# Runtime-indexed operands on the scalar and tensor engines: an index tile, two short register-indexed loops before phase A, and their semaphore counts

A Trainium2 kernel in raw Bass, reviewed for correctness before it was run.

## The reference

~~~python
import numpy as np
import jax
import jax.numpy as jnp
def _softmax(x, axis=-1):
    return jax.nn.softmax(x, axis=axis)
def _gelu(x):
    return jax.nn.gelu(x, approximate=True)
def _silu(x):
    return jax.nn.silu(x)
def _sigmoid(x):
    return jax.nn.sigmoid(x)
def _layernorm(x, axis=-1, eps=1e-05):
    m = jnp.mean(x, axis=axis, keepdims=True)
    v = jnp.var(x, axis=axis, keepdims=True)
    return (x - m) / jnp.sqrt(v + eps)
def _scatter_add(tgt, idx, src, axis=0):
    return tgt.at[idx].add(src)
def _segment_sum(src, seg, n):
    return jax.ops.segment_sum(src, seg, n)
kernel_name = 'mk_flamingo_gated_d2_seqx_r8_33f818'
def setup_inputs(seed: int=0):
    np.random.seed(seed)
    _w = jnp.asarray
    def _rec_inputs():
        import jax
        import jax.numpy as jnp
        _rk = jax.random.key(seed)
        x = -0.0005207 + 1.001 * jax.random.normal(jax.random.fold_in(_rk, 1), (64, 64, 128), jnp.float32)
        _lenS = 64 - jax.random.randint(jax.random.fold_in(_rk, 7), (64,), 0, max(1, 64 // 4) + 1, jnp.int32)
        _lenS2 = 64 - jax.random.randint(jax.random.fold_in(_rk, 8), (64,), 0, max(1, 64 // 4) + 1, jnp.int32)
        _ctx_1024P = jax.random.normal(jax.random.fold_in(_rk, 11), (64, 16, 128), jnp.float32)
        _ctx_1024c = jax.random.dirichlet(jax.random.fold_in(_rk, 511), 0.3 * jnp.ones((16,), jnp.float32), (64, 64))
        _ctx_1024t = jnp.einsum('bsk,bkd->bsd', _ctx_1024c, _ctx_1024P)
        _ctx_1024t = _ctx_1024t * jax.lax.rsqrt(jnp.mean(jnp.square(_ctx_1024t)) + 1e-12) * 0.953939
        ctx_1024 = -0.000514642 + 1.00011 * (_ctx_1024t + 0.3 * jax.random.normal(jax.random.fold_in(_rk, 611), (64, 64, 128), jnp.float32))
        _g = jax.random.normal(jax.random.fold_in(_rk, 9001), (2, 2), jnp.float32)
        _g = jnp.sign(_g) * jnp.maximum(jnp.abs(_g), 1.0) + (_g == 0) * 1.0
        g_xattn = _g[0]
        g_ffn = _g[1]
        return (x, ctx_1024, g_xattn, g_ffn)
    x, ctx_1024, g_xattn, g_ffn = _rec_inputs()
    def _L0_xattn_setup():
        import jax, jax.numpy as jnp
        import numpy as np
        D_MODEL = 128
        FFN = 512
        E = 8
        K = 2
        B, S = (4, 64)
        key = jax.random.key(seed)
        ks = jax.random.split(key, 8)
        scale_in = 1.0 / np.sqrt(D_MODEL)
        scale_ffn = 1.0 / np.sqrt(FFN)
        return {'x': jax.random.normal(ks[0], (B, S, D_MODEL), jnp.float32), 'context': jax.random.normal(ks[1], (B, S, D_MODEL), jnp.float32), 'Wg': jax.random.normal(ks[2], (D_MODEL, E), jnp.float32) * scale_in, 'bg': jnp.zeros((E,), jnp.float32), 'W1': jax.random.normal(ks[3], (E, D_MODEL, FFN), jnp.float32) * scale_in, 'b1': jnp.zeros((E, FFN), jnp.float32), 'W2': jax.random.normal(ks[4], (E, FFN, D_MODEL), jnp.float32) * scale_ffn, 'b2': jnp.zeros((E, D_MODEL), jnp.float32)}
    _L0_xattn_all = _L0_xattn_setup()
    _L0_xattn_in = {k: v for k, v in _L0_xattn_all.items() if k in ('Wg', 'bg', 'W1', 'b1', 'W2', 'b2')}
    del _L0_xattn_all
    def _L0_ffn_setup():
        import jax, jax.numpy as jnp
        import numpy as np
        E = 32
        H = 128
        I = 64
        G = 8
        TKG = 4
        TOPK = 8
        NSH = 2
        SCALE = 2.5
        key = jax.random.key(seed)
        ks = jax.random.split(key, 10)
        s = 0.02
        return {'hidden_states': jax.random.normal(ks[0], (2, 128, H), jnp.float32), 'gate_w': jax.random.normal(ks[1], (E, H), jnp.float32) * s, 'gate_bias': jax.random.normal(ks[2], (E,), jnp.float32) * s, 'w_gate': jax.random.normal(ks[3], (E, I, H), jnp.float32) * s, 'w_up': jax.random.normal(ks[4], (E, I, H), jnp.float32) * s, 'w_down': jax.random.normal(ks[5], (E, H, I), jnp.float32) * s, 'sh_gate': jax.random.normal(ks[6], (I * NSH, H), jnp.float32) * s, 'sh_up': jax.random.normal(ks[7], (I * NSH, H), jnp.float32) * s, 'sh_down': jax.random.normal(ks[8], (H, I * NSH), jnp.float32) * s}
    _L0_ffn_all = _L0_ffn_setup()
    _L0_ffn_in = {k: v for k, v in _L0_ffn_all.items() if k in ('gate_w', 'gate_bias', 'w_gate', 'w_up', 'w_down', 'sh_gate', 'sh_up', 'sh_down')}
    del _L0_ffn_all
    def _L1_xattn_setup():
        import jax, jax.numpy as jnp
        import numpy as np
        D_MODEL = 128
        N_HEADS = 16
        D_K = D_MODEL // N_HEADS
        key = jax.random.key(seed)
        ks = jax.random.split(key, 11)
        B, L, S = (2, 256, 256)
        scale = 1.0 / np.sqrt(D_MODEL)
        return {'x_q': jax.random.normal(ks[0], (B, L, D_MODEL), jnp.float32), 'x_k': jax.random.normal(ks[1], (B, S, D_MODEL), jnp.float32), 'x_v': jax.random.normal(ks[2], (B, S, D_MODEL), jnp.float32), 'W_Q': jax.random.normal(ks[3], (D_MODEL, D_MODEL), jnp.float32) * scale, 'b_Q': jax.random.normal(ks[4], (D_MODEL,), jnp.float32) * 0.01, 'W_K': jax.random.normal(ks[5], (D_MODEL, D_MODEL), jnp.float32) * scale, 'b_K': jax.random.normal(ks[6], (D_MODEL,), jnp.float32) * 0.01, 'W_V': jax.random.normal(ks[7], (D_MODEL, D_MODEL), jnp.float32) * scale, 'b_V': jax.random.normal(ks[8], (D_MODEL,), jnp.float32) * 0.01, 'W_O': jax.random.normal(ks[9], (D_MODEL, D_MODEL), jnp.float32) * scale, 'b_O': jax.random.normal(ks[10], (D_MODEL,), jnp.float32) * 0.01}
    _L1_xattn_all = _L1_xattn_setup()
    _L1_xattn_in = {k: v for k, v in _L1_xattn_all.items() if k in ('W_Q', 'b_Q', 'W_K', 'b_K', 'W_V', 'b_V', 'W_O', 'b_O')}
    del _L1_xattn_all
    def _L1_ffn_setup():
        import jax, jax.numpy as jnp
        import numpy as np
        EMB = 128
        FF = 4 * EMB
        def _ternary(w):
            scale = jnp.maximum(jnp.mean(jnp.abs(w)), 1e-08)
            w_t = jnp.clip(jnp.round(w / scale), -1.0, 1.0)
            return w + jax.lax.stop_gradient(w_t - w)
        key = jax.random.key(seed)
        kx, k1, k2, kb1, kb2 = jax.random.split(key, 5)
        x = jax.random.normal(kx, (4, 256, EMB), dtype=jnp.float32)
        lim1 = 1.0 / np.sqrt(EMB)
        lim2 = 1.0 / np.sqrt(FF)
        W1 = jax.random.uniform(k1, (FF, EMB), jnp.float32, -lim1, lim1)
        b1 = jax.random.uniform(kb1, (FF,), jnp.float32, -lim1, lim1)
        W2 = jax.random.uniform(k2, (EMB, FF), jnp.float32, -lim2, lim2)
        b2 = jax.random.uniform(kb2, (EMB,), jnp.float32, -lim2, lim2)
        return {'x': x, 'W1': W1, 'b1': b1, 'W2': W2, 'b2': b2}
    _L1_ffn_all = _L1_ffn_setup()
    _L1_ffn_in = {k: v for k, v in _L1_ffn_all.items() if k in ('W1', 'b1', 'W2', 'b2')}
    del _L1_ffn_all
    return {'x': x, 'ctx_1024': ctx_1024, 'g_xattn': g_xattn, 'g_ffn': g_ffn, 'L0_xattn_Wg': _L0_xattn_in['Wg'], 'L0_xattn_bg': _L0_xattn_in['bg'], 'L0_xattn_W1': _L0_xattn_in['W1'], 'L0_xattn_b1': _L0_xattn_in['b1'], 'L0_xattn_W2': _L0_xattn_in['W2'], 'L0_xattn_b2': _L0_xattn_in['b2'], 'L0_ffn_gate_w': _L0_ffn_in['gate_w'], 'L0_ffn_gate_bias': _L0_ffn_in['gate_bias'], 'L0_ffn_w_gate': _L0_ffn_in['w_gate'], 'L0_ffn_w_up': _L0_ffn_in['w_up'], 'L0_ffn_w_down': _L0_ffn_in['w_down'], 'L0_ffn_sh_gate': _L0_ffn_in['sh_gate'], 'L0_ffn_sh_up': _L0_ffn_in['sh_up'], 'L0_ffn_sh_down': _L0_ffn_in['sh_down'], 'L1_xattn_W_Q': _L1_xattn_in['W_Q'], 'L1_xattn_b_Q': _L1_xattn_in['b_Q'], 'L1_xattn_W_K': _L1_xattn_in['W_K'], 'L1_xattn_b_K': _L1_xattn_in['b_K'], 'L1_xattn_W_V': _L1_xattn_in['W_V'], 'L1_xattn_b_V': _L1_xattn_in['b_V'], 'L1_xattn_W_O': _L1_xattn_in['W_O'], 'L1_xattn_b_O': _L1_xattn_in['b_O'], 'L1_ffn_W1': _L1_ffn_in['W1'], 'L1_ffn_b1': _L1_ffn_in['b1'], 'L1_ffn_W2': _L1_ffn_in['W2'], 'L1_ffn_b2': _L1_ffn_in['b2']}
def reference(x, ctx_1024, g_xattn, g_ffn, L0_xattn_Wg, L0_xattn_bg, L0_xattn_W1, L0_xattn_b1, L0_xattn_W2, L0_xattn_b2, L0_ffn_gate_w, L0_ffn_gate_bias, L0_ffn_w_gate, L0_ffn_w_up, L0_ffn_w_down, L0_ffn_sh_gate, L0_ffn_sh_up, L0_ffn_sh_down, L1_xattn_W_Q, L1_xattn_b_Q, L1_xattn_W_K, L1_xattn_b_K, L1_xattn_W_V, L1_xattn_b_V, L1_xattn_W_O, L1_xattn_b_O, L1_ffn_W1, L1_ffn_b1, L1_ffn_W2, L1_ffn_b2):
    import jax
    import jax.numpy as jnp
    def _L0_xattn_ref(x, context, Wg, bg, W1, b1, W2, b2):
        import jax, jax.numpy as jnp
        import numpy as np
        D_MODEL = 128
        FFN = 512
        E = 8
        K = 2
        B, S = (4, 64)
        logits = jnp.einsum('bsd,de->bse', context, Wg) + bg
        scores_topk, idx_topk = jax.lax.top_k(logits, K)
        weights = jax.nn.softmax(scores_topk, axis=-1)
        combine = jnp.sum(jax.nn.one_hot(idx_topk, E, dtype=weights.dtype) * weights[..., None], axis=-2)
        h = jax.nn.relu(jnp.einsum('bsd,edf->bsef', x, W1) + b1)
        y = jnp.einsum('bsef,efd->bsed', h, W2) + b2
        out = jnp.einsum('bsed,bse->bsd', y, combine)
        return out
    def _L0_ffn_ref(hidden_states, gate_w, gate_bias, w_gate, w_up, w_down, sh_gate, sh_up, sh_down):
        import jax, jax.numpy as jnp
        import numpy as np
        E = 32
        H = 128
        I = 64
        G = 8
        TKG = 4
        TOPK = 8
        NSH = 2
        SCALE = 2.5
        B, S, Hd = hidden_states.shape
        h = hidden_states.reshape(-1, Hd)
        logits = h.astype(jnp.float32) @ gate_w.T
        scores = jax.nn.sigmoid(logits)
        sc = scores + gate_bias
        grp = sc.reshape(-1, G, E // G)
        group_scores = jax.lax.top_k(grp, 2)[0].sum(-1)
        gidx = jax.lax.top_k(group_scores, TKG)[1]
        gmask = jnp.sum(jax.nn.one_hot(gidx, G, dtype=sc.dtype), axis=1)
        smask = jnp.repeat(gmask, E // G, axis=1)
        masked = jnp.where(smask > 0, sc, jnp.zeros_like(sc))
        tki = jax.lax.top_k(masked, TOPK)[1]
        tkw = jnp.take_along_axis(scores, tki, axis=1)
        tkw = tkw / (tkw.sum(-1, keepdims=True) + 1e-20)
        tkw = tkw * SCALE
        combine = (jax.nn.one_hot(tki, E, dtype=tkw.dtype) * tkw[..., None]).sum(1)
        g = jax.nn.silu(jnp.einsum('th,eih->tei', h, w_gate))
        u = jnp.einsum('th,eih->tei', h, w_up)
        routed = jnp.einsum('tei,ehi->th', g * u * combine[:, :, None], w_down)
        sg = jax.nn.silu(h @ sh_gate.T)
        shared = sg * (h @ sh_up.T) @ sh_down.T
        return (routed + shared).reshape(B, S, Hd)
    def _L1_xattn_ref(x_q, x_k, x_v, W_Q, b_Q, W_K, b_K, W_V, b_V, W_O, b_O):
        import jax, jax.numpy as jnp
        import numpy as np
        D_MODEL = 128
        N_HEADS = 16
        D_K = D_MODEL // N_HEADS
        B, L, _ = x_q.shape
        S = x_k.shape[1]
        H, dk = (N_HEADS, D_K)
        Q = (x_q @ W_Q + b_Q).reshape(B, L, H, dk).transpose(0, 2, 1, 3)
        K = (x_k @ W_K + b_K).reshape(B, S, H, dk).transpose(0, 2, 1, 3)
        V = (x_v @ W_V + b_V).reshape(B, S, H, dk).transpose(0, 2, 1, 3)
        scores = jnp.einsum('bhld,bhsd->bhls', Q, K) / jnp.sqrt(jnp.float32(dk))
        attn = jax.nn.softmax(scores, axis=-1)
        ctx = jnp.einsum('bhls,bhsd->bhld', attn, V)
        ctx = ctx.transpose(0, 2, 1, 3).reshape(B, L, H * dk)
        out = ctx @ W_O + b_O
        return out
    def _L1_ffn_ref(x, W1, b1, W2, b2):
        import jax, jax.numpy as jnp
        import numpy as np
        EMB = 128
        FF = 4 * EMB
        def _ternary(w):
            scale = jnp.maximum(jnp.mean(jnp.abs(w)), 1e-08)
            w_t = jnp.clip(jnp.round(w / scale), -1.0, 1.0)
            return w + jax.lax.stop_gradient(w_t - w)
        h = jnp.einsum('bsd,fd->bsf', x, _ternary(W1)) + b1
        h = jax.nn.gelu(h, approximate=False)
        out = jnp.einsum('bsf,df->bsd', h, _ternary(W2)) + b2
        return out
    x = x + jnp.tanh(g_xattn[0]) * _L0_xattn_ref(_layernorm(x, axis=-1), ctx_1024, L0_xattn_Wg, L0_xattn_bg, L0_xattn_W1, L0_xattn_b1, L0_xattn_W2, L0_xattn_b2)
    x = x + jnp.tanh(g_ffn[0]) * _L0_ffn_ref(_layernorm(x, axis=-1), L0_ffn_gate_w, L0_ffn_gate_bias, L0_ffn_w_gate, L0_ffn_w_up, L0_ffn_w_down, L0_ffn_sh_gate, L0_ffn_sh_up, L0_ffn_sh_down)
    x = x + jnp.tanh(g_xattn[1]) * _L1_xattn_ref(_layernorm(x, axis=-1), ctx_1024, ctx_1024, L1_xattn_W_Q, L1_xattn_b_Q, L1_xattn_W_K, L1_xattn_b_K, L1_xattn_W_V, L1_xattn_b_V, L1_xattn_W_O, L1_xattn_b_O)
    x = x + jnp.tanh(g_ffn[1]) * _L1_ffn_ref(_layernorm(x, axis=-1), L1_ffn_W1, L1_ffn_b1, L1_ffn_W2, L1_ffn_b2)
    return x
_drawn_inputs = setup_inputs
def setup_inputs(seed=0):
    import zlib
    import numpy as np
    out = dict(_drawn_inputs(seed))
    spreads = {'g_ffn': (-1.0, 0.2),
     'L0_xattn_bg': (0.0, 0.1),
     'L0_xattn_b1': (0.0, 0.1),
     'L0_xattn_b2': (0.0, 0.1)}
    factors = {'L0_ffn_gate_w': 8.0,
     'L0_ffn_gate_bias': 8.0,
     'L0_ffn_w_gate': 8.0,
     'L0_ffn_w_up': 8.0,
     'L0_ffn_w_down': 8.0,
     'L0_ffn_sh_gate': 8.0,
     'L0_ffn_sh_up': 8.0,
     'L0_ffn_sh_down': 8.0,
     'L1_xattn_b_Q': 64.0,
     'L1_xattn_b_K': 200.0,
     'L1_xattn_b_V': 19.247,
     'L1_xattn_b_O': 17.778,
     'L1_ffn_b1': 8.0,
     'L1_ffn_b2': 200.0}
    for name, (base, spread) in spreads.items():
        noise = np.random.default_rng([zlib.crc32(name.encode()), seed]).standard_normal(out[name].shape)
        drawn = base * np.exp(spread * noise) if base else spread * noise
        out[name] = jnp.asarray(drawn.astype(out[name].dtype))
    for name, factor in factors.items():
        out[name] = (out[name] * factor).astype(out[name].dtype)
    return out
~~~

## The kernel before

This version passed the check below.

Parts that the change does not touch are left out, as marked.

~~~python
from contextlib import ExitStack
import concourse.bass as bass
from concourse import mybir
F32 = mybir.dt.float32
F16 = mybir.dt.float16
ALU = mybir.AluOpType
ACT = mybir.ActivationFunctionType
AX = mybir.AxisListType
P = 128
CT = 512
JT = CT // P
WSCALE = 64.0
EPS = 1e-5
SEQ = 64
HEADS, DK = 16, 8
ROUTED_SCALE = 2.5
class Chain:
    def __init__(self, eng, sem):
        self.eng, self.sem, self.n = eng, sem, 0
    def __call__(self, ins):
        ins.then_inc(self.sem, 1)
        self.n += 1
# ... lines 23 to 49 left out
def build_flamingo(nc, x_d, ctxT_d, g_xattn_d, g_ffn_d, wg_d, bg_d, w1_d, b1_d, w2_d, b2_d,
                   gate_w_d, gate_bias_d, w_gate_d, w_up_d, w_down_d, sh_gate_d, sh_up_d, sh_down_d,
                   wq_d, bq_d, wk_d, bk_d, wv_d, bv_d, wo_d, bo_d, f1_d, fb1_d, f2_d, fb2_d, out_d):
    T = x_d.shape[0]
    NT, NC = T // P, T // CT
    E8, FC = 8, 4
    E32, PAIRS = 32, 16
    NP = PAIRS + 1
    GROUPS, PER_GROUP, TOP_GROUPS = 8, 4, 4
    NB = CT // SEQ
    BP = NB // 2
    V9 = DK + 1
    with ExitStack() as ctx:
        def sb(name, shape, dt):
            return ctx.enter_context(nc.sbuf_tensor(name, shape, dt))
        def sem(name):
            return ctx.enter_context(nc.semaphore(name))
        x_sb = sb("x_sb", [P, NT, P], F32)
        w1 = sb("w1", [P, 2, E8 * FC * P], F16)
        w2 = sb("w2", [P, 2, E8 * FC * P], F16)
        wgu_g = sb("wgu_g", [P, 2, NP * P], F16)
        wgu_u = sb("wgu_u", [P, 2, NP * P], F16)
        wdn = sb("wdn", [P, 2, NP * P], F16)
        watt = sb("watt", [P, 2, 4 * P], F16)
        wgate = sb("wgate", [P, 2, E8 + E32], F16)
        wt1 = sb("wt1", [P, FC * P], F16)
        wt2 = sb("wt2", [P, FC * P], F16)
        b2s = sb("b2s", [1, 2, E8 * P], F16)
        stage = sb("stage", [P, 2, 2048], F32)
        tern = sb("tern", [P, 2, FC * P], F32)
        tern_neg = sb("tern_neg", [P, 2, FC * P], F32)
        b1T = sb("b1T", [P, E8 * FC], F32)
        b2row = sb("b2row", [1, E8 * P], F32)
        bg_bc = sb("bg_bc", [P, E8], F32)
        gbias_bc = sb("gbias_bc", [P, JT, E32], F32)
        bq_col = sb("bq_col", [P, 1], F32)
        bqs_col = sb("bqs_col", [P, 1], F32)
        bk_col = sb("bk_col", [P, 1], F32)
        bv_bc = sb("bv_bc", [P, P], F32)
        bv8 = sb("bv8", [P, NB * SEQ], F32)
        bo4 = sb("bo4", [P, JT, P], F32)
        fb1_col = sb("fb1_col", [P, FC], F32)
        fb2_4 = sb("fb2_4", [P, JT, P], F32)
        gates = sb("gates", [P, 4], F32)
        tg = sb("tg", [P, 4], F32)
        tgs = sb("tgs", [P, 4], F32)
        ident = sb("ident", [P, P], F32)
        ones = sb("ones", [P, P], F32)
        ones16 = sb("ones16", [1, CT], F16)
        unscale16 = sb("unscale16", [1, P], F16)
        tri = sb("tri", [P, 8, 8], F32)
        hm = sb("hm", [P, 4, 4], F32)
        headmask = sb("headmask", [P, 4], F32)
        sel = sb("sel", [2 * E32, PAIRS, 2, SEQ], F16)
        half_pow = sb("half_pow", [P, JT], F32)
        tern_sum = sb("tern_sum", [P, 2], F32)
        tern_hs = sb("tern_hs", [P, 2], F32)
        tern_nhs = sb("tern_nhs", [P, 2], F32)
        staged = [sem("staged0"), sem("staged1")]
        split_hi_done = sem("split_hi_done")
        split_lo_done = sem("split_lo_done")
        small_loaded = sem("small_loaded")
        x_loaded = sem("x_loaded")
        tern_loaded = sem("tern_loaded")
        const_ready = sem("const_ready")
        pool_step = sem("pool_step")
        tern_abs_ready = sem("tern_abs_ready")
        tern_total_ready = sem("tern_total_ready")
        tern_ready = sem("tern_ready")
        tanh_ready = sem("tanh_ready")
        tgs_ready = sem("tgs_ready")
        dve_chain = sem("dve_chain")
        act_chain = sem("act_chain")
        nA, nB, nC, nD = (Norm(n, sb, sem) for n in ("A", "B", "C", "D"))
        cx = {}
        for s in ("A", "C"):
            cx[s] = dict(f=sb(f"cx{s}_f", [P, CT], F32), hi=sb(f"cx{s}_hi", [P, CT], F16),
                         lo=sb(f"cx{s}_lo", [P, CT], F16), loaded=sem(f"cx{s}_loaded"),
                         hi_ready=sem(f"cx{s}_hi_ready"), lo_ready=sem(f"cx{s}_lo_ready"))
        a_logits = sb("a_logits", [P, JT, E8], F32)
        rk_gt = sb("rk_gt", [P, JT, 8, 8], F32)
        rk_eq = sb("rk_eq", [P, JT, 8, 8], F32)
        rk = sb("rk", [P, JT, 8], F32)
        a_max = sb("a_max", [P, JT], F32)
        a_sum = sb("a_sum", [P, JT], F32)
        a_rec = sb("a_rec", [P, JT], F32)
        a_exp = sb("a_exp", [P, JT, E8], F32)
        a_w = sb("a_w", [P, JT, E8], F32)
        a_r = sb("a_r", [P, 4, CT], F32)
        halves = stage[:, :, :].bitcast(F16).rearrange("p h (b k t) -> p h b k t", b=2, k=FC)
        a_hh, a_hl = halves[:, 0], halves[:, 1]
        a_acc = sb("a_acc", [P, JT, P], F32)
        a_logit_ready = sem("a_logit_ready")
        a_shift_ready = sem("a_shift_ready")
        a_exp_ready = sem("a_exp_ready")
        a_h_ready = sem("a_h_ready")
        a_hi_ready = sem("a_hi_ready")
        a_lo_ready = sem("a_lo_ready")
        a_y_ready = sem("a_y_ready")
# ... lines 149 to 203 left out
        c_rec = sb("c_rec", [P, HEADS], F32)
        c_on = a_r[:, 0, :].rearrange("p (j h k) -> p j h k", h=HEADS, k=DK)
        c_oh, c_ol = tern_neg[:, 0, 0:CT // 2].bitcast(F16), tern_neg[:, 0, CT // 2:].bitcast(F16)
        c_y = a_r[:, 1, :].rearrange("p (j d) -> p j d", d=P)
        c_qp_ready = sem("c_qp_ready")
        c_q_ready = sem("c_q_ready")
# ... lines 210 to 224 left out
        c_ol_ready = sem("c_ol_ready")
        c_y_ready = sem("c_y_ready")
        c_y_used = sem("c_y_used")
        c_x_done = sem("c_x_done")
        d_g = w2[:, 0, :].bitcast(F32).rearrange("p (k t) -> p k t", k=FC)
        d_gh = w2[:, 1, 0:FC * CT].rearrange("p (k t) -> p k t", k=FC)
        d_gl = w2[:, 1, FC * CT:].rearrange("p (k t) -> p k t", k=FC)
        d_y = a_r[:, 2, :].rearrange("p (j d) -> p j d", d=P)
        x_out = a_r[:, 3, :].rearrange("p (j d) -> p j d", d=P)
        d_h_ready = sem("d_h_ready")
        d_g_ready = sem("d_g_ready")
        d_gl_ready = sem("d_gl_ready")
        d_y_ready = sem("d_y_ready")
        d_x_ready = sem("d_x_ready")
        stored = sem("stored")
        ps4 = ctx.enter_context(nc.psum_tensor("ps4", [P, 4, 512], F32))
        ps2 = ctx.enter_context(nc.psum_tensor("ps2", [P, 2, 512], F32))
        ps_out = ctx.enter_context(nc.psum_tensor("ps_out", [P, 512], F32))
        ps_misc = ctx.enter_context(nc.psum_tensor("ps_misc", [P, 512], F32))
        x_dram = x_d.rearrange("(n p) d -> p n d", p=P)
        out_dram = out_d.rearrange("(n p) d -> p n d", p=P)
        def cols(w, a, n):
            return w[:, 0, a:a + n], w[:, 1, a:a + n]
        H = 2048
        WG0, WA0, WS0 = 0, E8 + E32, E8 + E32 + 4 * P
        JOBS = [
            [(cols(wgate, 0, E8), wg_d), (cols(wgate, E8, E32), gate_w_d),
             (cols(watt, 0, P), wq_d), (cols(watt, P, P), wk_d), (cols(watt, 2 * P, P), wv_d),
             (cols(watt, 3 * P, P), wo_d), (cols(wgu_g, PAIRS * P, P), sh_gate_d),
             (cols(wgu_u, PAIRS * P, P), sh_up_d), (cols(wdn, PAIRS * P, P), sh_down_d)],
            [(cols(w1, 0, H), w1_d[:, 0:H])], [(cols(w1, H, H), w1_d[:, H:2 * H])],
            [(cols(w2, 0, H), w2_d[:, 0:H])], [(cols(w2, H, H), w2_d[:, H:2 * H])],
            [(cols(wgu_g, 0, H), w_gate_d)], [(cols(wgu_u, 0, H), w_up_d)], [(cols(wdn, 0, H), w_down_d)],
        ]
        SMALL = [
            (b1T[:, :], b1_d), (b2row[:, :], b2_d), (bg_bc[:, :], bg_d.partition_broadcast(P)),
            (bq_col[:, :], bq_d), (bk_col[:, :], bk_d), (fb1_col[:, :], fb1_d),
            (gates[:, 0:2], g_xattn_d.partition_broadcast(P)), (gates[:, 2:4], g_ffn_d.partition_broadcast(P)),
        ] + [(gbias_bc[:, j, :], gate_bias_d.partition_broadcast(P)) for j in range(JT)] \
          + [(bv_bc[:, :], bv_d.partition_broadcast(P))] \
          + [(bo4[:, j, :], bo_d.partition_broadcast(P)) for j in range(JT)] \
          + [(fb2_4[:, j, :], fb2_d.partition_broadcast(P)) for j in range(JT)]
        N_CONST = 10
        GX0, GF0, GX1, GF1 = 0, 2, 1, 3
        def xt(c, j):
            return x_sb[:, bass.ds(c * JT + j, 1), :].rearrange("p a d -> p (a d)")
        def xchunk(c):
            return x_sb[:, bass.ds(c * JT, JT), :]
        LOOP = (3, NC - 1)
        def has(c):
            return not isinstance(c, int) or 0 <= c < NC
        def upto(c):
            return max(0, min(c, NC)) if isinstance(c, int) else c
        def run_pipeline(eng, body):
            for i in range(LOOP[0]):
                body(i)
            with eng.Fori(*LOOP) as i:
                body(i)
            for i in range(LOOP[1], NC + 2):
                body(i)
        def run_chunks(eng, body):
            body(0)
            with eng.Fori(1, NC) as i:
                body(i)
        nA.used, nB.used = (a_h_ready, E8 * FC), (b_gu_ready, NP)
        nC.used, nD.used = (c_qp_ready, 1), (d_h_ready, FC)
        cx["A"]["used"], cx["C"]["used"] = (a_logit_ready, 1), (c_vp_ready, 1)
        block = ctx.enter_context(nc.Block())
        @block.sync
        def _(sp):
            with nc.allow_non_contiguous_dma(reason="small columns and broadcasts, once"):
                for dst, src in SMALL:
                    sp.dma_start(dst, src).then_inc(small_loaded, 16)
            for n, job in enumerate(JOBS):
                if n >= 2:
                    sp.wait_ge(split_hi_done, n - 1)
                    sp.wait_ge(split_lo_done, n - 1)
                at = 0
                for (hi, _), src in job:
                    w = hi.shape[1]
                    sp.dma_start(stage[:, n % 2, at:at + w], src).then_inc(staged[n % 2], 16)
                    at += w
                if n == 0:
                    sp.dma_start(x_sb[:, :, :], x_dram).then_inc(x_loaded, 16)
            sp.dma_start(tern[:, 0, :], f1_d).then_inc(tern_loaded, 16)
            sp.dma_start(tern[:, 1, :], f2_d).then_inc(tern_loaded, 16)
            def load_ctx(s, c):
                at_least(sp, cx[s]["hi_ready"], c)
                at_least(sp, cx[s]["lo_ready"], c)
                sp.dma_start(cx[s]["f"][:, :], ctxT_d[:, bass.ds(c * CT, CT)]).then_inc(cx[s]["loaded"], 16)
            def store(c):
                sp.wait_ge(d_x_ready, c + 1)
                sp.dma_start(out_dram[:, bass.ds(c * JT, JT), :], x_out[:, :, :]).then_inc(stored, 16)
            run_chunks(sp, lambda c: load_ctx("A", c))
            load_ctx("C", 0)
            load_ctx("C", 1)
            with sp.Fori(2, NC) as i:
                load_ctx("C", i)
                store(i - 2)
            for c in (NC - 2, NC - 1):
                store(c)
            sp.wait_ge(stored, 16 * NC)
        @block.gpsimd
        def _(pool):
            steps = [0]
            def step(ins):
                ins.then_inc(pool_step, 1)
                steps[0] += 1
                pool.wait_ge(pool_step, steps[0])
            step(pool.memset(ident[:, :], 0.0))
            pool.affine_select(out=ident[:, :], in_=ident[:, :], compare_op=ALU.not_equal, fill=1.0, base=0,
                               pattern=[[-1, P]], channel_multiplier=1).then_inc(const_ready, 1)
            pool.memset(ones[:, :], 1.0).then_inc(const_ready, 1)
            pool.memset(ones16[:, :], 1.0).then_inc(const_ready, 1)
            pool.memset(unscale16[:, :], 1.0 / WSCALE).then_inc(const_ready, 1)
            pool.memset(half_pow[:, :], -0.5).then_inc(const_ready, 1)
            step(pool.memset(tri[:, :, :], 1.0))
            pool.affine_select(out=tri[:, :, :], in_=tri[:, :, :], compare_op=ALU.is_gt, fill=0.0, base=0,
                               pattern=[[1, 8], [-1, 8]], channel_multiplier=0).then_inc(const_ready, 1)
            v = hm[:, :, :]
            step(pool.memset(v, 1.0))
            step(pool.affine_select(out=v, in_=v, compare_op=ALU.is_ge, fill=0.0, base=0,
                                    pattern=[[-32, 4], [-8, 4]], channel_multiplier=1))
            step(pool.affine_select(out=v, in_=v, compare_op=ALU.is_ge, fill=0.0, base=7,
                                    pattern=[[32, 4], [8, 4]], channel_multiplier=-1))
            step(pool.tensor_tensor(hm[:, 0:2, :], hm[:, 0:2, :], hm[:, 2:4, :], ALU.add))
            pool.tensor_tensor(headmask[:, :], hm[:, 0, :], hm[:, 1, :], ALU.add).then_inc(const_ready, 1)
            step(pool.memset(sel[:, :, :, :], 0.0))
            step(pool.affine_select(out=sel[:, :, :, :], in_=sel[:, :, :, :], compare_op=ALU.not_equal,
                                    fill=1.0 / WSCALE, base=0, pattern=[[-2, PAIRS], [-1, 2], [0, SEQ]],
                                    channel_multiplier=1))
            pool.affine_select(out=sel[:, :, :, :], in_=sel[:, :, :, :], compare_op=ALU.not_equal,
                               fill=1.0 / WSCALE, base=-E32, pattern=[[-2, PAIRS], [-1, 2], [0, SEQ]],
                               channel_multiplier=1).then_inc(const_ready, 1)
            step(pool.memset(c_vbd[:, :, :, :, :], 0.0))
            pool.memset(c_vbd[0:SEQ, :, :, 0, DK:V9], 1.0).then_inc(const_ready, 1)
            pool.memset(c_vbd[SEQ:P, :, :, 1, DK:V9], 1.0).then_inc(const_ready, 1)
            def rstd(n, c):
                pool.wait_ge(n.var_ready, c + 1)
                pool.tensor_tensor(n.rstd[:, :], n.var_eps[:, :], half_pow[:, :], ALU.pow).then_inc(n.rstd_ready, 1)
            def low_part(c, e):
                pool.wait_ge(b_ah_ready, NP * c + e + 1)
                at_least(pool, b_down_done, NP * c + max(e - 2, 0))
                pool.tensor_tensor(b_al[:, e % 3, :], b_act[:, e % 2, :], b_ah[:, e % 3, :],
                                   ALU.subtract).then_inc(b_al_ready, 1)
            pool.wait_ge(const_ready, N_CONST)
            run_chunks(pool, lambda c: rstd(nA, c))
            rstd(nB, 0)
            def body(i):
                for e in range(NP):
                    if e == 0 and has(i - 1):
                        rstd(nC, i - 1)
                    if e == 9 and has(i - 2):
                        rstd(nD, i - 2)
                    if e == 15 and has(i + 1):
                        rstd(nB, i + 1)
                    if has(i):
                        low_part(i, e)
            run_pipeline(pool, body)
        @block.scalar
        def _(act):
            for n, job in enumerate(JOBS):
                act.wait_ge(staged[n % 2], 16 * sum(len(JOBS[m]) for m in range(n % 2, n + 1, 2)))
                at = 0
                for (hi, _), src in job:
                    w = hi.shape[1]
                    last = act.activation(hi, stage[:, n % 2, at:at + w], ACT.Copy, scale=WSCALE)
                    at += w
                last.then_inc(split_hi_done, 1)
            act.wait_ge(small_loaded, 16 * len(SMALL))
            act.activation(tg[:, :], gates[:, :], ACT.Tanh).then_inc(tanh_ready, 1)
            act.activation(b2s[:, 0, :], b2row[:, :], ACT.Copy, scale=WSCALE).then_inc(tanh_ready, 1)
            act.activation(bqs_col[:, :], bq_col[:, :], ACT.Copy, scale=DK ** -0.5).then_inc(tanh_ready, 1)
            act.wait_ge(tanh_ready, 3)
            def norm_hi(n, c):
                act.wait_ge(n.xT_ready, c + 1)
                at_least(act, n.used[0], n.used[1] * c)
                at_least(act, n.lo_ready, c)
                act.activation(n.hi[:, :], ps_misc[:, :], ACT.Copy).then_inc(n.hi_ready, 1)
            def ctx_hi(s, c):
                act.wait_ge(cx[s]["loaded"], 16 * (c + 1))
                at_least(act, cx[s]["used"][0], cx[s]["used"][1] * c)
                at_least(act, cx[s]["lo_ready"], c)
                act.activation(cx[s]["hi"][:, :], cx[s]["f"][:, :], ACT.Copy).then_inc(cx[s]["hi_ready"], 1)
            def a_chunk(c):
                ctx_hi("A", c)
                norm_hi(nA, c)
                act.wait_ge(a_shift_ready, c + 1)
                act.activation(a_exp[:, :, :], a_exp[:, :, :], ACT.Exp).then_inc(a_exp_ready, 1)
                for e in range(E8):
                    for k in range(FC):
                        n = E8 * FC * c + FC * e + k
                        act.wait_ge(a_h_ready, n + 1)
                        at_least(act, a_lo_ready, n - 3)
                        if k == 0:
                            at_least(act, a_y_ready, E8 * c + e - 1)
                        bias = b1T[:, FC * e + k:FC * e + k + 1]
                        act.activation(a_r[:, k, :], ps4[:, k, :], ACT.Relu, bias=bias, scale=1.0 / WSCALE)
                        act.activation(a_hh[:, e % 2, k, :], ps4[:, k, :], ACT.Relu, bias=bias,
                                       scale=1.0 / WSCALE).then_inc(a_hi_ready, 1)
            act.wait_ge(split_lo_done, len(JOBS))
            run_chunks(act, a_chunk)
            act.wait_ge(a_y_ready, E8 * NC)
            def score(c):
                act.wait_ge(b_route_ready, c + 1)
                at_least(act, b_comb_ready, c)
                act.activation(b_th[:, :], ps_misc[:, 0:JT * E32], ACT.Tanh, scale=0.5 / WSCALE)\
                   .then_inc(b_score_ready, 1)
            def comb_hi(c):
                act.wait_ge(b_combT_ready, c + 1)
                at_least(act, b_gu_ready, NP * c)
                at_least(act, b_cl_ready, c)
                act.activation(b_cT[0:E32, :], ps_misc[0:E32, :], ACT.Copy, scale=ROUTED_SCALE)\
                   .then_inc(b_ch_ready, 1)
            def silu(c, e):
                act.wait_ge(b_g_ready, NP * c + e + 1)
                at_least(act, b_u_used, NP * c + max(e - 1, 0))
                act.activation(b_silu[:, e % 2, :], ps4[:, e % 2, :], ACT.Silu, scale=1.0 / WSCALE)\
                   .then_inc(b_silu_ready, 1)
            def act_hi(c, e):
                act.wait_ge(b_act_ready, NP * c + e + 1)
                at_least(act, b_down_done, NP * c + max(e - 2, 0))
                act.activation(b_ah[:, e % 3, :], b_act[:, e % 2, :], ACT.Copy).then_inc(b_ah_ready, 1)
            def b_copy(c):
                act.wait_ge(b_down_done, NP * (c + 1))
                at_least(act, b_y_ready, c)
                act.activation(b_yT[:, :], ps_out[:, :], ACT.Copy).then_inc(b_yT_ready, 1)
            def query(c):
                act.wait_ge(c_qp_ready, c + 1)
                at_least(act, c_ql_ready, c)
                at_least(act, c_s_ready, BP * c)
                scale = DK ** -0.5 / WSCALE
                act.activation(c_q[:, :], ps_misc[:, :], ACT.Identity, bias=bqs_col[:, 0:1], scale=scale)
                act.activation(c_qh[:, :], ps_misc[:, :], ACT.Identity, bias=bqs_col[:, 0:1], scale=scale)\
                   .then_inc(c_q_ready, 1)
            def key(c):
                act.wait_ge(c_kp_ready, c + 1)
                at_least(act, c_km_ready, c)
                act.activation(c_k[:, :], ps_misc[:, :], ACT.Identity, bias=bk_col[:, 0:1], scale=1.0 / WSCALE)
                act.activation(c_kh[:, :], ps_misc[:, :], ACT.Identity, bias=bk_col[:, 0:1],
                               scale=1.0 / WSCALE).then_inc(c_k_ready, 1)
            def exps(c, p):
                act.wait_ge(c_shift_ready, BP * c + p + 1)
                act.activation(c_p[:, p % 2, :], c_p[:, p % 2, :], ACT.Exp).then_inc(c_exp_ready, 1)
# ... lines 469 to 478 left out
            def gelu(c, k):
                act.wait_ge(d_h_ready, FC * c + k + 1)
                at_least(act, d_gl_ready, FC * (c - 1) + k + 1)
                act.activation(d_g[:, k, :], ps4[:, k, :], ACT.Gelu, bias=fb1_col[:, k:k + 1])\
                   .then_inc(d_g_ready, 1)
            norm_hi(nB, 0)
            score(0)
            comb_hi(0)
            def body(i):
                B, C, D = i, i - 1, i - 2
# ... lines 489 to 530 left out
        def _(dve):
            chain = Chain(dve, dve_chain)
            TT, TS, STT = dve.tensor_tensor, dve.tensor_scalar, dve.scalar_tensor_tensor
            def split_lo(n):
                dve.wait_ge(split_hi_done, n + 1)
                at = 0
                for (hi, lo), src in JOBS[n]:
                    w = hi.shape[1]
                    last = STT(out=lo, in0=stage[:, n % 2, at:at + w], scalar=WSCALE, in1=hi, op0=ALU.mult,
                               op1=ALU.subtract)
                    at += w
                last.then_inc(split_lo_done, 1)
            for n in range(len(JOBS)):
                split_lo(n)
            dve.wait_ge(tanh_ready, 3)
            STT(out=b2s[:, 1, :], in0=b2row[:, :], scalar=WSCALE, in1=b2s[:, 0, :], op0=ALU.mult,
                op1=ALU.subtract).then_inc(split_lo_done, 1)
            TS(tgs[:, :], tg[:, :], 1.0 / WSCALE, None, ALU.mult).then_inc(tgs_ready, 1)
            dve.wait_ge(tern_loaded, 32)
            dve.tensor_reduce(tern_sum[:, :], tern[:, :, :], AX.X, ALU.add, apply_absolute_value=True)\
               .then_inc(tern_abs_ready, 1)
            dve.wait_ge(tern_total_ready, 1)
# ... lines 553 to 560 left out
            chain.sync()
            for k, w in enumerate((wt1, wt2)):
                STT(out=w[:, :], in0=tern[:, k, :], scalar=tern_hs[:, k:k + 1], in1=tern_neg[:, k, :],
                    op0=ALU.is_gt, op1=ALU.subtract).then_inc(tern_ready, 1)
# ... lines 565 to 601 left out
            def a_route(c):
                shape = [P, JT, E8]
                dve.wait_ge(a_logit_ready, c + 1)
                chain(STT(out=a_logits[:, :, :], in0=ps_out[:, 0:JT * E8].rearrange("p (j e) -> p j e", e=E8),
                          scalar=1.0 / WSCALE, in1=bg_bc[:, :].unsqueeze(1).to_broadcast(shape),
                          op0=ALU.mult, op1=ALU.add))
                chain.sync()
# ... lines 609 to 623 left out
            def a_lo(c, e):
                for k in range(FC):
                    n = E8 * FC * c + FC * e + k
                    dve.wait_ge(a_hi_ready, n + 1)
                    if k == 0:
                        at_least(dve, a_y_ready, E8 * c + e - 1)
                    TT(a_hl[:, e % 2, k, :], a_r[:, k, :], a_hh[:, e % 2, k, :], ALU.subtract)\
                        .then_inc(a_lo_ready, 1)
            def a_add(c, e):
# ... lines 633 to 657 left out
            dve.wait_ge(tgs_ready, 1)
            dve.wait_ge(const_ready, N_CONST)
            dve.wait_ge(small_loaded, 16 * len(SMALL))
            for odd, rows in ((0, slice(0, SEQ)), (1, slice(SEQ, P))):
# ... lines 662 to 721 left out
            def pair(c, e):
                n = NP * c + e
                dve.wait_ge(b_silu_ready, n + 1)
                dve.wait_ge(b_gu_ready, n + 1)
                TT(b_su[:, e % 2, :], ps4[:, 2 + e % 2, :], b_silu[:, e % 2, :], ALU.mult).then_inc(b_u_used, 1)
                dve.wait_ge(b_u_used, n + 1)
                at_least(dve, b_al_ready, NP * c + max(e - 1, 0))
# ... lines 729 to 747 left out
            def values(c):
                dve.wait_ge(c_vp_ready, c + 1)
                at_least(dve, c_o_ready, BP * c)
                for odd, rows in ((0, slice(0, SEQ)), (1, slice(SEQ, P))):
                    out = c_vbd[rows, :, :, odd, 0:DK].rearrange("p b n k -> p (b n) k")
                    last = STT(out=out, in0=ps_misc[rows, :].rearrange("p (n k) -> p n k", k=DK),
                               scalar=1.0 / WSCALE, in1=bv8[rows, :].rearrange("p (n k) -> p n k", k=DK),
                               op0=ALU.mult, op1=ALU.add)
                last.then_inc(c_v_ready, 1)
            def shift(c, p):
                s = ps4[:, :, 0:4 * SEQ].rearrange("p q (r s) -> p q r s", s=SEQ)
                dve.wait_ge(c_s_ready, BP * c + p + 1)
                m = c_max[:, :].rearrange("p (q r) -> p q r", r=4)
# ... lines 761 to 778 left out
            def c_update(c):
                dve.wait_ge(c_y_ready, c + 1)
                STT(out=c_y[:, :, :], in0=ps_out[:, :].rearrange("p (j d) -> p j d", d=P), scalar=1.0 / WSCALE,
                    in1=bo4[:, :, :], op0=ALU.mult, op1=ALU.add).then_inc(c_y_used, 1)
                dve.wait_ge(c_y_used, c + 1)
# ... lines 784 to 806 left out
            def body(i):
                B, C, D = i, i - 1, i - 2
# ... lines 809 to 851 left out
                    heads_norm(C, 1)
                if has(B + 1):
                    route_top(B + 1)
                if has(C):
                    heads_norm(C, 2)
                    heads_norm(C, 3)
                    o_lo(C)
                if has(B + 1):
                    comb_lo(B + 1)
                if has(C):
                    c_update(C)
                if has(D):
                    for k in range(FC):
                        gelu_split(D, k)
                    d_update(D)
            run_pipeline(dve, body)
        @block.tensor
        def _(pe):
            def split_mm(out, w, x, start=True, stop=True):
                pe.matmul(out, w[0], x[0], start=start, stop=False)
                pe.matmul(out, w[0], x[1], start=False, stop=False)
                return pe.matmul(out, w[1], x[0], start=False, stop=stop)
            def wpart(w, k):
                return w[:, 0, k * P:(k + 1) * P], w[:, 1, k * P:(k + 1) * P]
            def transpose4(out, src):
                for j in range(JT):
                    last = pe.transpose(out[:, j * P:(j + 1) * P], src[:, j, :], ident[:, :])
                return last
            misc = []
            def misc_use(sem_, count):
                if misc:
                    pe.wait_ge(*misc.pop())
                misc.append((sem_, count))
            def norm_T(n, c):
                misc_use(n.lo_ready, c + 1)
                pe.wait_ge(n.xn_ready, c + 1)
                transpose4(ps_misc, n.xn).then_inc(n.xT_ready, 1)
            pe.wait_ge(const_ready, N_CONST)
            pe.wait_ge(tern_abs_ready, 1)
            pe.matmul(ps_out[:, 0:2], ones[:, :], tern_sum[:, :], start=True, stop=True)\
              .then_inc(tern_total_ready, 1)
            pe.wait_ge(tern_ready, 2)
            pe.wait_ge(split_hi_done, len(JOBS))
            pe.wait_ge(split_lo_done, len(JOBS) + 1)
            def a_hidden(c, e):
                for k in range(FC):
                    n = E8 * FC * c + FC * e + k
                    at_least(pe, a_hi_ready, n - FC + 1)
                    split_mm(ps4[:, k, :], wpart(w1, FC * e + k), (nA.hi[:, :], nA.lo[:, :]))\
                        .then_inc(a_h_ready, 1)
            def a_out(c, e):
                pe.wait_ge(a_lo_ready, FC * (E8 * c + e + 1))
                at_least(pe, a_y_used, E8 * c + e - 1)
                for j in range(JT):
                    out, t = ps2[:, e % 2, j * P:(j + 1) * P], slice(j * P, (j + 1) * P)
                    for k in range(FC):
                        h = (a_hh[:, e % 2, k, t], a_hl[:, e % 2, k, t])
                        split_mm(out, h, wpart(w2, FC * e + k), start=(k == 0), stop=False)
                    for part in range(2):
                        last = pe.matmul(out, ones16[:, 0:P], b2s[:, part, e * P:(e + 1) * P], start=False,
                                         stop=(part == 1))
                last.then_inc(a_y_ready, 1)
            def a_chunk(c):
                norm_T(nA, c)
                pe.wait_ge(cx["A"]["hi_ready"], c + 1)
                pe.wait_ge(cx["A"]["lo_ready"], c + 1)
                at_least(pe, a_y_used, E8 * c)
                for j in range(JT):
                    t = slice(j * P, (j + 1) * P)
                    ch, cl = cx["A"]["hi"][:, t], cx["A"]["lo"][:, t]
                    out = ps_out[:, j * E8:(j + 1) * E8]
                    split_mm(out, (ch, cl), (wgate[:, 0, 0:E8], wgate[:, 1, 0:E8]), stop=False)
                    last = pe.matmul(out, cl, wgate[:, 1, 0:E8], start=False, stop=True)
                last.then_inc(a_logit_ready, 1)
                pe.wait_ge(nA.hi_ready, c + 1)
                pe.wait_ge(nA.lo_ready, c + 1)
                a_hidden(c, 0)
                for e in range(1, E8):
                    a_hidden(c, e)
                    a_out(c, e - 1)
                a_out(c, E8 - 1)
            a_chunk(0)
            with pe.Fori(1, NC) as i:
                misc[:] = [(nA.lo_ready, i)]
                a_chunk(i)
            misc[:] = [(nA.lo_ready, NC)]
            def route(c):
# ... lines 939 to 941 left out
                for j in range(JT):
# ... lines 943 to 945 left out
                    split_mm(out, (nB.hi[:, t], nB.lo[:, t]), g, stop=False)
                    last = pe.matmul(out, nB.lo[:, t], g[1], start=False, stop=True)
                last.then_inc(b_route_ready, 1)
            def comb_T(c):
# ... lines 950 to 954 left out
            def gate_up(c, e):
# ... lines 956 to 961 left out
                at_least(pe, b_u_used, NP * c + max(e - 1, 0))
                split_mm(ps4[:, e % 2, :], wpart(wgu_g, e), x).then_inc(b_g_ready, 1)
                split_mm(ps4[:, 2 + e % 2, :], wpart(wgu_u, e), x)
                at_least(pe, b_act_ready, NP * c + max(e - 1, 0))
                if e < PAIRS:
                    w = sel[:, e, :, :].rearrange("p a b -> p (a b)")
                    last = pe.matmul(ps2[:, e % 2, :], w, b_cT[:, :], start=True, stop=True)
                else:
                    last = pe.matmul(ps2[:, e % 2, :], unscale16[:, :], ones16[:, :], start=True, stop=True)
                last.then_inc(b_gu_ready, 1)
            def down(c, e):
# ... lines 973 to 1007 left out
            def scores(c, i, p):
# ... lines 1009 to 1014 left out
                for half in range(2):
                    t = slice((2 * p + half) * SEQ, (2 * p + half + 1) * SEQ)
                    for q in range(4):
                        rows = slice(32 * q, 32 * q + 32)
                        out = ps4[half * SEQ:half * SEQ + SEQ, q, 0:4 * SEQ]
                        last = split_mm(out, (c_qh[rows, t], c_ql[rows, t]),
                                        (c_km[rows, 0, :, t], c_km[rows, 1, :, t]))
# ... lines 1022 to 1031 left out
            def weighted(c, i, p):
# ... lines 1033 to 1038 left out
                for half in range(2):
                    for h in range(HEADS // 2):
                        o = h * 2 * V9
                        last = pe.matmul(ps_out[half * SEQ:half * SEQ + SEQ, o:o + 2 * V9],
                                         c_pT[:, p % 2, h, half * SEQ:half * SEQ + SEQ],
                                         c_vbd[:, 2 * p + half, h, :, :].rearrange("p a b -> p (a b)"),
                                         start=True, stop=True)
                last.then_inc(c_o_ready, 1)
            def o_T(c):
# ... lines 1048 to 1060 left out
            def d_hidden(c, i):
# ... lines 1062 to 1065 left out
                for k in range(FC):
                    w = wt1[:, k * P:(k + 1) * P]
                    pe.matmul(ps4[:, k, :], w, nD.hi[:, :], start=True, stop=False)
                    pe.matmul(ps4[:, k, :], w, nD.lo[:, :], start=False, stop=True).then_inc(d_h_ready, 1)
            def d_out(c, i):
                pe.wait_ge(d_gl_ready, FC * (c + 1))
# ... lines 1072 to 1083 left out
            def body(i):
                B, C, D = i, i - 1, i - 2
# ... lines 1086 to 1133 left out
            for i in range(LOOP[0]):
                body(i)
            with pe.Fori(*LOOP) as i:
                body(i)
            misc[:] = [(b_cl_ready, LOOP[1] + 1)]
            for i in range(LOOP[1], NC + 2):
                body(i)
def kernel(**inputs):
    import numpy as np
    import concourse.bacc as bacc
    from concourse import mybir as mb
    from concourse.bass_utils import run_bass_kernel_spmd
    a = {k: np.asarray(v) for k, v in inputs.items()}
    T = a["x"].shape[0] * a["x"].shape[1]
# ... lines 1148 to 1177 left out
    args = [nc.dram_tensor(k, v.shape, mb.dt.from_np(v.dtype), kind="ExternalInput").ap()
            for k, v in arrays.items()]
    args.append(nc.dram_tensor("out", (T, P), mb.dt.float32, kind="ExternalOutput").ap())
# ... lines 1181 to 1184 left out
~~~

## The change

The change exercises operand addresses chosen at run time, as a step towards selecting experts by an index held in SBUF. GpSimd fills an int32 tile `ei` with zeros. The scalar engine then loops eight times, loading an index and using it to pick a bias column. The tensor engine loops eight times, using a loaded index first for the stationary and then for the moving operand of a matmul. The results go to scratch space that phase A overwrites, so the kernel's output should not change.

~~~diff
--- before.py
+++ after.py
@@ -102,8 +102,9 @@
         headmask = sb("headmask", [P, 4], F32)
         sel = sb("sel", [2 * E32, PAIRS, 2, SEQ], F16)
         half_pow = sb("half_pow", [P, JT], F32)
         tern_sum = sb("tern_sum", [P, 2], F32)
+        ei = sb("ei", [1, 64], mybir.dt.int32)
         tern_hs = sb("tern_hs", [P, 2], F32)
         tern_nhs = sb("tern_nhs", [P, 2], F32)
         staged = [sem("staged0"), sem("staged1")]
         split_hi_done = sem("split_hi_done")
@@ -263,9 +264,9 @@
         ] + [(gbias_bc[:, j, :], gate_bias_d.partition_broadcast(P)) for j in range(JT)] \
           + [(bv_bc[:, :], bv_d.partition_broadcast(P))] \
           + [(bo4[:, j, :], bo_d.partition_broadcast(P)) for j in range(JT)] \
           + [(fb2_4[:, j, :], fb2_d.partition_broadcast(P)) for j in range(JT)]
-        N_CONST = 10
+        N_CONST = 11
         GX0, GF0, GX1, GF1 = 0, 2, 1, 3
         def xt(c, j):
             return x_sb[:, bass.ds(c * JT + j, 1), :].rearrange("p a d -> p (a d)")
         def xchunk(c):
@@ -334,8 +335,9 @@
             step(pool.memset(ident[:, :], 0.0))
             pool.affine_select(out=ident[:, :], in_=ident[:, :], compare_op=ALU.not_equal, fill=1.0, base=0,
                                pattern=[[-1, P]], channel_multiplier=1).then_inc(const_ready, 1)
             pool.memset(ones[:, :], 1.0).then_inc(const_ready, 1)
+            pool.memset(ei[:, :], 0).then_inc(const_ready, 1)
             pool.memset(ones16[:, :], 1.0).then_inc(const_ready, 1)
             pool.memset(unscale16[:, :], 1.0 / WSCALE).then_inc(const_ready, 1)
             pool.memset(half_pow[:, :], -0.5).then_inc(const_ready, 1)
             step(pool.memset(tri[:, :, :], 1.0))
@@ -422,8 +424,13 @@
                         act.activation(a_r[:, k, :], ps4[:, k, :], ACT.Relu, bias=bias, scale=1.0 / WSCALE)
                         act.activation(a_hh[:, e % 2, k, :], ps4[:, k, :], ACT.Relu, bias=bias,
                                        scale=1.0 / WSCALE).then_inc(a_hi_ready, 1)
             act.wait_ge(split_lo_done, len(JOBS))
+            act.wait_ge(const_ready, N_CONST)
+            with act.Fori(0, 8) as i:
+                r = act.value_load(ei[0:1, bass.ds(i, 1)], min_val=0, max_val=3)
+                act.activation(a_r[:, 0, 0:128], ones[:, :], ACT.Relu, bias=b1T[:, bass.ds(r * 4, 1)], scale=1.0 / WSCALE).then_inc(tanh_ready, 1)
+            act.wait_ge(tanh_ready, 11)
             run_chunks(act, a_chunk)
             act.wait_ge(a_y_ready, E8 * NC)
             def score(c):
                 act.wait_ge(b_route_ready, c + 1)
@@ -890,8 +897,12 @@
             pe.wait_ge(tern_abs_ready, 1)
             pe.matmul(ps_out[:, 0:2], ones[:, :], tern_sum[:, :], start=True, stop=True)\
               .then_inc(tern_total_ready, 1)
             pe.wait_ge(tern_ready, 2)
+            with pe.Fori(0, 8) as i:
+                r = pe.value_load(ei[0:1, bass.ds(i, 1)], min_val=0, max_val=3)
+                pe.matmul(ps4[:, 0, 0:128], wt1[:, bass.ds(r * 128, P)], wt1[:, 0:128], start=True, stop=True)
+                pe.matmul(ps4[:, 0, 0:128], wt1[:, 0:P], wt1[:, bass.ds(r * 128, 128)], start=True, stop=True)
             pe.wait_ge(split_hi_done, len(JOBS))
             pe.wait_ge(split_lo_done, len(JOBS) + 1)
             def a_hidden(c, e):
                 for k in range(FC):
~~~

## The check

The check is the build for the chip, then a run in the instruction-level simulator with its race detector on. The run must end, and the outputs must be finite and agree with the reference within bounds. The ways it can end:

A. it passes
B. a data race: two accesses to the same memory (SBUF, PSUM or DRAM) that nothing orders, a PSUM bank conflict among them
C. a semaphore race: a wait that different increments can meet, or an increment or clear that is not ordered with a wait and can change what the wait sees
D. deadlock or hang: instructions wait on each other for ever, whether the build finds the cycle, the simulator stops, or the run times out
E. NaN or inf turns up in an output or on the way
F. wrong values: finite, but they differ from the reference by more than the check allows
G. a read of memory that was never written or still holds another tile's data, or an access out of bounds
H. the build refuses the kernel: no space, an operand or instruction that the hardware rules do not allow, or a check of the builder such as low-precision accumulation
I. the chip stops the program with an error

## The review, before the run

**Constant semaphore.** The old increments of `const_ready` are ident, ones, ones16, unscale16, half_pow, tri, headmask, sel and the two `c_vbd` memsets, ten in all. The `ei` memset makes eleven, and `N_CONST = 11` matches. All come from GpSimd. Every visible waiter uses `N_CONST`, so no partial count is ambiguous.

**`ei`.** It has one writer, the memset. ACT reads it after the new `act.wait_ge(const_ready, N_CONST)`. PE reads it after its existing wait on the same count. The loop index runs 0 to 7 in a 64-wide tile, and the whole tile is written.

**`tanh_ready`.** ACT makes three increments and waits for 3 before anything else. The loop adds eight, and `act.wait_ge(tanh_ready, 11)` equals 3 + 8. DVE waits only for 3. The first three increments always come first from the same engine, so the later eight cannot satisfy that wait early.

**Deadlock.** ACT newly needs only `const_ready`, which GpSimd finishes before it waits on any other engine. PE gains no semaphore wait. Neither loop can close a cycle.

**ACT loop operands.** `b1T` is covered by the earlier `small_loaded` wait, and `ones` by `const_ready`. With r at most 3, `r * 4` reaches column 12 of 32. Input and output are both [128,128] fp32.

**ACT loop output.** `a_r[:, 0, 0:128]` has no other user this early. `c_on` is a phase C alias of it, and DVE reads it only after `a_hi_ready`. The wait for 11 orders the loop before the first `a_chunk` write. Between the eight trips nothing waits, so this is a write after write on one engine. ScalarE is a strict FIFO, and existing code already relies on its order: `c_q` is covered by the increment on the later `c_qh` activation. Nothing reads the scratch value. A detector that demanded a semaphore even here would report a race. GpSimd's `step` between the overlapping `c_vbd` memsets shows the author sometimes adds one.

**PE loop operands.** `pe.wait_ge(tern_ready, 2)` covers both `wt1` and `wt2`. `r * 128 + 128` is at most 512, the width of `wt1`. Both operands are fp16 [128,128], and the values are ternary.

**PE loop output.** `ps4[:, 0, 0:128]` is one bank with no reader yet. Every matmul is complete with `start=True, stop=True`. The first `a_hidden` starts the bank again with `start=True`, so neither old data nor written-bits carry over. The Trainium skill's PSUM page says matmuls on this engine start and complete in program order, which closes the same-engine overwrite. ACT reads `ps4` only after `a_h_ready`, which the new matmuls do not increment, so no count shifts.

**Numerics.** All scratch values are finite, and both destinations are fully rewritten before use. Phase A and later phases are unchanged.

**Build.** Dynamic slices already exist on `x_sb`. The visible code had none as a matmul weight operand or as an activation's bias pointer, and no `value_load` on PE or ACT. The bias at `b1T[:, bass.ds(r * 4, 1)]` is a pointer operand rather than a tensor pattern, so a refusal to encode it from a register is possible. `ei` also costs 256 bytes per partition in a kernel that aliases heavily, and omitted allocations prevent an exact total.

The place that deserves the least trust is the ACT loop: its register-indexed bias first, then its unsynchronised repeated write to `a_r`. No line shown makes either one illegal.

Chances: A 62%, B 12%, C 3%, D 2%, E 1%, F 2%, G 2%, H 14%, I 2%.

Forecast: A

## The result

The version failed with a data race.

~~~text
RaceCondition: Single-core race (core 0)
WRITE(a_r) without proper synchronization with prior op WRITE(a_r) which is Activation instruction #20, but this WRITE is only synchronized with Activation instructions through #19.
Prior Instruction I-591 : ACT Activation out=[dt.float32@a_r_set:[[2048, 128], [1, 128]]] in=[dt.float32@ones_set:[[128, 128], [1, 128]], dt.float32@b1T_set:R[Activation_tmp_589][[32, 128], [1, 1]], 0.015625, 0] func=ActivationFunctionType.Relu  update:S[tanh_ready]++1
Current Instruction I-591 : ACT Activation out=[dt.float32@a_r_set:[[2048, 128], [1, 128]]] in=[dt.float32@ones_set:[[128, 128], [1, 128]], dt.float32@b1T_set:R[Activation_tmp_589][[32, 128], [1, 1]], 0.015625, 0] func=ActivationFunctionType.Relu  update:S[tanh_ready]++1
~~~

## The repair

A later version passed the same check. Against the failing version:

~~~diff
--- before.py
+++ after.py
@@ -423,18 +423,19 @@
                         bias = b1T[:, FC * e + k:FC * e + k + 1]
                         act.activation(a_r[:, k, :], ps4[:, k, :], ACT.Relu, bias=bias, scale=1.0 / WSCALE)
                         act.activation(a_hh[:, e % 2, k, :], ps4[:, k, :], ACT.Relu, bias=bias,
                                        scale=1.0 / WSCALE).then_inc(a_hi_ready, 1)
             act.wait_ge(split_lo_done, len(JOBS))
             act.wait_ge(const_ready, N_CONST)
             with act.Fori(0, 8) as i:
                 r = act.value_load(ei[0:1, bass.ds(i, 1)], min_val=0, max_val=3)
                 act.activation(a_r[:, 0, 0:128], ones[:, :], ACT.Relu, bias=b1T[:, bass.ds(r * 4, 1)], scale=1.0 / WSCALE).then_inc(tanh_ready, 1)
+                act.wait_ge(tanh_ready, i + 4)
             act.wait_ge(tanh_ready, 11)
             run_chunks(act, a_chunk)
             act.wait_ge(a_y_ready, E8 * NC)
             def score(c):
                 act.wait_ge(b_route_ready, c + 1)
                 at_least(act, b_comb_ready, c)
                 act.activation(b_th[:, :], ps_misc[:, 0:JT * E32], ACT.Tanh, scale=0.5 / WSCALE)\
                    .then_inc(b_score_ready, 1)
             def comb_hi(c):
~~~

## Why

The fault is a write-after-write between trips of the new ACT loop. Each of its eight trips runs `act.activation(a_r[:, 0, 0:128], ones[:, :], ACT.Relu, ...)`, and the destination does not depend on `i` or `r`. Every trip therefore overwrites the bytes the trip before it wrote. Each trip signals completion with `.then_inc(tanh_ready, 1)`, but ACT does not wait on that semaphore inside the loop. The only wait that covers these increments, `act.wait_ge(tanh_ready, 11)`, comes after the last trip. It orders the loop against `run_chunks(act, a_chunk)`, not one trip against the next.

The numbers in the message can be counted out.

- Job 0 has nine entries and jobs 1 to 7 have one each, so the weight split issues 16 activations.
- The `tg`, `b2s` and `bqs_col` activations bring the total to 19.
- Those last three increment `tanh_ready`, and `act.wait_ge(tanh_ready, 3)` waits for all of them. ACT is therefore known to have finished through #19.
- The activation of trip `i = 0` is #20.
- At trip `i = 1` ACT has met no wait that covers #20, so its write to `a_r` is "only synchronized with Activation instructions through #19".

This assumes the detector numbers activations from 1 and gives `value_load` no number. The fit with 19 supports that. Prior and current instruction are both I-591 because the activation in the loop body is one instruction run repeatedly.

The repair adds `act.wait_ge(tanh_ready, i + 4)` after the activation. Before the loop the semaphore stands at 3, and by the end of trip `i` it has received `i + 1` more, which makes `i + 4`. Each wait is therefore met exactly when that trip's own activation has completed. Trip 1 cannot write until #20 is done, and the same holds for every later pair. This supplies the missing order between trips rather than hiding the accesses from the detector. At `i = 7` the value is 11, so the old wait after the loop becomes redundant, though harmless.

The rest of the change has nothing to do with the failure. The repaired version keeps `ei`, `N_CONST = 11`, the register-indexed bias `b1T[:, bass.ds(r * 4, 1)]` and the whole PE loop, and it passes. The PE loop also overwrites one place, `ps4[:, 0, 0:128]`, twice a trip with no wait. The passing run shows that the detector accepts this from matmuls on the tensor engine while rejecting the same shape from activations into SBUF.

Writing each trip to its own slice of scratch would also remove the overlap (not run). The evidence does not settle why the detector treats the two engines differently. Unordered ACT writes to disjoint bytes of one tensor do pass: in job 0 the first two activations write neighbouring columns of `wgate` with no wait between them.

## On a chip

No wrong output is to be expected from it in this kernel, going by the code. `ei` is all zero, so all eight trips write identical bytes, and `act.wait_ge(tanh_ready, 11)` holds back phase A, which rewrites that part of `a_r` before anything reads it. If the index varied and the result were used, nothing shown settles whether overlapping activations land their writes in order.

## The review in hindsight

The review found the exact place and named the mechanism: "Between the eight trips nothing waits, so this is a write after write on one engine." It even said that a detector demanding a semaphore there "would report a race". It then chose A.

The step that went wrong was closing the suspicion with "ScalarE is a strict FIFO, and existing code already relies on its order: `c_q` is covered by the increment on the later `c_qh` activation." That precedent does not match. `c_q` and `c_qh` are different buffers, and the pair shows one increment vouching for an earlier write, not one write overtaking another on the same bytes.

The matching precedents pointed the other way. In the visible GpSimd setup code each overlapping rewrite follows a `step(...)`: ident, tri, hm, sel and `c_vbd`. "Sometimes" understated that. ACT's own rewrite of `a_r[:, k, :]` in `a_chunk` waits on `at_least(act, a_lo_ready, n - 3)`. DVE reaches that count only after `a_hi_ready` from the earlier write, so that rewrite is ordered through a semaphore.

The PE loop was rightly judged safe. The build refusal given 14%, partly for the register-indexed bias, did not happen, since the message shows that operand encoded.

## What to carry to other kernels

When a change adds a loop that writes a fixed scratch address, treat trip `i` and trip `i + 1` as two writers and look for a wait between them. On ScalarE, an increment per trip with one wait after the loop did not count as order here, while a wait for start value plus `i + 1` inside the loop did. Matmuls overwriting one PSUM region on the tensor engine passed without such a wait, so judge each engine separately. Scratch data that nobody reads is checked like any other.
